# A change to a kernel

A Trainium2 kernel in Tile for eight cores. Each change is traced through the code before it is run; then its result is given, and at the end why.

## The inputs

From the reference program:

~~~python
kernel_name = 'mk_xattn_seq_d1_seqx_r2_879c67'
_drawn_inputs = setup_float32
def setup_float32(seed: int=0):
    np.random.seed(seed)
    _w = jnp.asarray
    def _rec_inputs():
        import jax
        import jax.numpy as jnp
        _rk = jax.random.key(0)
        x = 7.22e-05 + 1 * jax.random.normal(jax.random.fold_in(_rk, 1), (32, 256, 1024), jnp.float32)
        _lenS = 256 - jax.random.randint(jax.random.fold_in(_rk, 7), (32,), 0, max(1, 256 // 4) + 1, jnp.int32)
        _lenS2 = 256 - jax.random.randint(jax.random.fold_in(_rk, 8), (32,), 0, max(1, 256 // 4) + 1, jnp.int32)
        _ctx_2048P = jax.random.normal(jax.random.fold_in(_rk, 11), (32, 16, 1024), jnp.float32)
        _ctx_2048c = jax.random.dirichlet(jax.random.fold_in(_rk, 511), 0.3 * jnp.ones((16,), jnp.float32), (32, 256))
        _ctx_2048t = jnp.einsum('bsk,bkd->bsd', _ctx_2048c, _ctx_2048P)
        _ctx_2048t = _ctx_2048t * jax.lax.rsqrt(jnp.mean(jnp.square(_ctx_2048t)) + 1e-12) * 0.953939
        ctx_2048 = 4.13588e-05 + 0.999923 * (_ctx_2048t + 0.3 * jax.random.normal(jax.random.fold_in(_rk, 611), (32, 256, 1024), jnp.float32))
        return (x, ctx_2048)
    x, ctx_2048 = _rec_inputs()
    def _L0_xattn_setup():
        import jax, jax.numpy as jnp
        import numpy as np
        B, C, N = (8, 256, 1024)
        key = jax.random.key(0)
        ks = jax.random.split(key, 7)
        s = 1.0 / np.sqrt(C)
        return {'x': jax.random.normal(ks[0], (B, C, N), dtype=jnp.float32), 'y': jax.random.normal(ks[1], (B, C, N), dtype=jnp.float32), 'w_qk': jax.random.normal(ks[2], (C, C), dtype=jnp.float32) * s, 'w_v': jax.random.normal(ks[3], (C, C), dtype=jnp.float32) * s, 'b_v': jax.random.normal(ks[4], (C,), dtype=jnp.float32) * s, 'w_t': jax.random.normal(ks[5], (C, C), dtype=jnp.float32) * s, 'b_t': jax.random.normal(ks[6], (C,), dtype=jnp.float32) * s}
    _L0_xattn_all = _L0_xattn_setup()
    _L0_xattn_in = {k: v for k, v in _L0_xattn_all.items() if k in ('w_qk', 'w_v', 'b_v', 'w_t', 'b_t')}
    del _L0_xattn_all
    return {'x': x, 'ctx_2048': ctx_2048, 'L0_xattn_w_qk': _L0_xattn_in['w_qk'], 'L0_xattn_w_v': _L0_xattn_in['w_v'], 'L0_xattn_b_v': _L0_xattn_in['b_v'], 'L0_xattn_w_t': _L0_xattn_in['w_t'], 'L0_xattn_b_t': _L0_xattn_in['b_t']}
def setup_float32(seed=0):
    import zlib
    import numpy as np
    out = dict(_drawn_inputs(seed))
    spreads = {}
    factors = {}
    for name, (base, spread) in spreads.items():
        noise = np.random.default_rng([zlib.crc32(name.encode()), seed]).standard_normal(out[name].shape)
        drawn = base * np.exp(spread * noise) if base else spread * noise
        out[name] = jnp.asarray(drawn.astype(out[name].dtype))
    for name, factor in factors.items():
        out[name] = (out[name] * factor).astype(out[name].dtype)
    return out
def setup_inputs():
    return {k: jnp.asarray(v).astype(jnp.bfloat16) for k, v in setup_float32(0).items()}
~~~

## The kernel

This version passes the check below.

~~~python
import concourse.bass as bass
from concourse import mybir
from concourse.libnrt import (
    PhysicalAddress,
    get_dma_mask_from_physical,
    logical_to_physical_core_id,
)
from concourse.masks import make_identity
BF = mybir.dt.bfloat16
F32 = mybir.dt.float32
ALU = mybir.AluOpType
ACTF = mybir.ActivationFunctionType
ENG = mybir.EngineType
AX = mybir.AxisListType
NB = 4
DRAM_B = 1
NQ = 4
QW = 256
VP = 264
N_ARMS = 128
N_WARM = 4
def input_shard_spec():
    s = (("core_a", "core_b", "hbm"), None, None)
    return {"x": s, "ctx_2048": s}
def _route(arm, r):
    base = arm.logical - arm.logical % 8
    me = logical_to_physical_core_id(arm.logical, arm.node_id_4, trn_type="TRN2")
    to = logical_to_physical_core_id(base + r, arm.node_id_4, trn_type="TRN2")
    pa = PhysicalAddress.from_phys(to, node_id=arm.node_id_4)
    return pa, get_dma_mask_from_physical(me, to)
def kernel(tc, ins, outs):
    nc = tc.nc
    x, y = ins["x"], ins["ctx_2048"]
    w_qk, w_v, b_v = ins["L0_xattn_w_qk"], ins["L0_xattn_w_v"], ins["L0_xattn_b_v"]
    w_t, b_t = ins["L0_xattn_w_t"], ins["L0_xattn_b_t"]
    out = outs[0]
    with (
        tc.tile_pool(name="const", bufs=1) as cp,
        tc.tile_pool(name="big", bufs=1) as bp,
        tc.tile_pool(name="kxp", bufs=2) as kxp,
        tc.tile_pool(name="ep", bufs=18) as ep,
        tc.tile_pool(name="vp", bufs=2) as vp,
        tc.tile_pool(name="zp", bufs=6) as zp,
        tc.tile_pool(name="st", bufs=8) as st,
        tc.tile_pool(name="pe", bufs=3, space=bass.MemoryType.PSUM) as pe,
        tc.tile_pool(name="pz", bufs=1, space=bass.MemoryType.PSUM) as pz,
        tc.tile_pool(name="pm", bufs=1, space=bass.MemoryType.PSUM) as pm,
        tc.tile_pool(name="dram", bufs=1, space=bass.MemoryType.DRAM) as dp,
    ):
        land = {}
        for b in range(NB):
            for q in range(NQ):
                if b < DRAM_B:
                    land[b, q] = dp.tile([128, 7, 2, QW], BF, name=f"land{b}_{q}")
                else:
                    land[b, q] = bp.tile([128, 7, 2, QW], BF, name=f"land{b}_{q}")
        wqk = cp.tile([128, 2, 256], BF, name="wqk")
        wv = cp.tile([128, 2, 256], BF, name="wv")
        wt = cp.tile([128, 2, 256], BF, name="wt")
        bv = cp.tile([128, 2], BF, name="bv")
        btb = cp.tile([128, 256], BF, name="btb")
        xs = [bp.tile([128, 2, 1024], BF, name=f"xs{b}") for b in range(NB)]
        ys = [bp.tile([128, 2, 1024], BF, name=f"ys{b}") for b in range(NB)]
        xv = [x[b].rearrange("(k p) m -> p k m", p=128) for b in range(NB)]
        yv = [y[b].rearrange("(k p) m -> p k m", p=128) for b in range(NB)]
        nc.sync.dma_start(out=wqk[:], in_=w_qk.rearrange("(k p) c -> p k c", p=128))
        for h in range(2):
            nc.scalar.dma_start(out=xs[0][:, :, h * 512:(h + 1) * 512], in_=xv[0][:, :, h * 512:(h + 1) * 512])
        for h in range(2):
            nc.sync.dma_start(out=ys[0][:, :, h * 512:(h + 1) * 512], in_=yv[0][:, :, h * 512:(h + 1) * 512])
        warm = cp.tile([128, 512], BF, name="warm")
        nc.vector.memset(warm[:], 0.0)
        tiny = cp.tile([128, 1], F32, name="tiny")
        nc.scalar.activation(tiny[:], warm[:, 0:1], ACTF.Exp)
        nc.sync.dma_start(out=wt[:], in_=w_t.rearrange("(k p) c -> p k c", p=128))
        nc.sync.dma_start(out=wv[:], in_=w_v.rearrange("(k p) c -> p k c", p=128))
        with nc.allow_non_contiguous_dma(reason="256 bias elements"):
            nc.sync.dma_start(out=bv[:], in_=b_v.rearrange("(k p) -> p k", p=128))
        nc.sync.dma_start(out=btb[:], in_=b_t.rearrange("(o c) -> o c", o=1).to_broadcast([128, 256]))
        for b in range(1, NB):
            nc.sync.dma_start(out=xs[b][:], in_=xv[b])
            nc.sync.dma_start(out=ys[b][:], in_=yv[b])
        ident = cp.tile([128, 128], BF, name="ident")
        make_identity(nc, ident[:])
        negI = cp.tile([128, 128], BF, name="negI")
        nc.vector.tensor_scalar_mul(negI[:], ident[:], -1.0)
        bvb = cp.tile([128, 2, 128], BF, name="bvb")
        G = cp.tile([128, 2, 256], BF, name="G")
        wtT = cp.tile([128, 2, 256], BF, name="wtT")
        UT = cp.tile([128, 2, 256], BF, name="UT")
        ubn = cp.tile([128, 256], F32, name="ubn")
        cub = cp.tile([128, 256], F32, name="cub")
        with tc.manual_schedule(engines={ENG.PE}):
            wp = pe.tile([128, 1024], F32, name="e")
            for _ in range(N_WARM):
                nc.tensor.matmul(wp[:, 0:512], lhsT=warm[:, 0:128], rhs=warm[:], start=True, stop=True)
            g0 = pm.tile([128, 256], F32, name="mm")
            g1 = pz.tile([128, 256], F32, name="z")
            for ct, g in enumerate((g0, g1)):
                for k in range(2):
                    nc.tensor.matmul(g[:], lhsT=wqk[:, k, ct * 128:(ct + 1) * 128], rhs=wqk[:, k],
                                     start=k == 0, stop=k == 1)
            nc.scalar.copy(G[:, 0], g0[:])
            nc.vector.tensor_copy(G[:, 1], g1[:])
            kx = {}
            def project_k(b, ct, h, p):
                for k in range(2):
                    nc.tensor.matmul(p, lhsT=G[:, k, ct * 128:(ct + 1) * 128],
                                     rhs=xs[b][:, k, h * 512:(h + 1) * 512], start=k == 0, stop=k == 1)
            def project_k_first():
                kx[0] = kxp.tile([128, 2, 1024], BF, name="kx")
                for h in range(2):
                    p = pe.tile([128, 2, 512], F32, name="e")
                    for ct in range(2):
                        project_k(0, ct, h, p[:, ct])
                    nc.scalar.copy(kx[0][:, 0, h * 512:(h + 1) * 512], p[:, 0])
                    nc.vector.tensor_copy(kx[0][:, 1, h * 512:(h + 1) * 512], p[:, 1])
            def project_k_part(b, ct, h):
                if ct == 0 and h == 0:
                    kx[b] = kxp.tile([128, 2, 1024], BF, name="kx")
                p = pm.tile([128, 512], F32, name="mm")
                project_k(b, ct, h, p[:])
                nc.scalar.copy(kx[b][:, ct, h * 512:(h + 1) * 512], p[:])
            def weights_t():
                tp = pz.tile([128, 2, 2, 128], BF, name="z")
                for k in range(2):
                    for c in range(2):
                        nc.tensor.transpose(tp[:, c, k], wt[:, k, c * 128:(c + 1) * 128], ident[:])
                nc.vector.tensor_copy(wtT[:], tp[:].rearrange("p a b c -> p a (b c)"))
                for k in range(2):
                    nc.vector.tensor_copy(bvb[:, k], bv[:, k:k + 1].to_broadcast([128, 128]))
            def weights_u():
                u = pm.tile([128, 2, 256], F32, name="mm")
                for ct in range(2):
                    for k in range(2):
                        nc.tensor.matmul(u[:, ct], lhsT=wv[:, k, ct * 128:(ct + 1) * 128], rhs=wtT[:, k],
                                         start=k == 0, stop=k == 1)
                nc.scalar.copy(UT[:], u[:])
            def weights_b():
                ub = pm.tile([128, 256], F32, name="mm")
                for k in range(2):
                    nc.tensor.matmul(ub[:], lhsT=bvb[:, k], rhs=wtT[:, k], start=k == 0, stop=k == 1)
                nc.vector.tensor_scalar_mul(ubn[:], ub[:], -1e-7)
                nc.vector.tensor_tensor(out=cub[:], in0=ub[:], in1=btb[:], op=ALU.subtract)
            E, rs, vs, zt, res = {}, {}, {}, {}, {}
            def energy(b, i):
                e = pe.tile([128, 1024], F32, name="e")
                for h in range(2):
                    for k in range(2):
                        nc.tensor.matmul(e[:, h * 512:(h + 1) * 512], lhsT=ys[b][:, k, i * 128:(i + 1) * 128],
                                         rhs=kx[b][:, k, h * 512:(h + 1) * 512], start=k == 0, stop=k == 1)
                nm = st.tile([128, 1], F32, name="nm")
                nc.vector.tensor_reduce(nm[:], e[:], axis=AX.X, op=ALU.max, negate=True)
                et = ep.tile([128, 1024], BF, name="E")
                s = st.tile([128, 1], F32, name="s")
                nc.scalar.activation(et[:], e[:], ACTF.Exp, bias=nm[:], accum_out=s[:])
                E[b, i] = et
                r = st.tile([128, 1], F32, name="r")
                nc.vector.reciprocal(r[:], s[:])
                rs[b, i] = r
            def project_v(b, i):
                if i == 0:
                    vs[b] = vp.tile([128, 8, VP], BF, name="vs")
                p = pm.tile([128, 256], F32, name="mm")
                for k in range(2):
                    nc.tensor.matmul(p[:], lhsT=xs[b][:, k, i * 128:(i + 1) * 128], rhs=UT[:, k],
                                     start=k == 0, stop=k == 1)
                nc.scalar.activation(vs[b][:, i, 0:256], p[:], ACTF.Copy, scale=rs[b, i][:])
                nc.vector.tensor_copy(vs[b][:, i, 256:257], rs[b, i][:])
            def attend(b, i):
                if b < NB - 1:
                    z = pz.tile([128, 257], F32, name="z")
                else:
                    z = pe.tile([128, 1024], F32, name="e")
                for n in range(8):
                    nc.tensor.matmul(z[:, 0:257], lhsT=E[b, n][:, i * 128:(i + 1) * 128], rhs=vs[b][:, n, 0:257],
                                     start=n == 0, stop=n == 7)
                rc = st.tile([128, 1], F32, name="rc")
                c = st.tile([128, 1], F32, name="c")
                nc.vector.tensor_scalar_add(c[:], z[:, 256:257], 1e-7)
                nc.vector.reciprocal(rc[:], c[:])
                d = st.tile([128, 256], F32, name="d")
                nc.vector.scalar_tensor_tensor(out=d[:], in0=ubn[:], scalar=rc[:], in1=cub[:],
                                               op0=ALU.mult, op1=ALU.add)
                t = zp.tile([128, 256], BF, name="zt")
                nc.vector.scalar_tensor_tensor(out=t[:], in0=z[:, 0:256], scalar=rc[:], in1=d[:],
                                               op0=ALU.mult, op1=ALU.add)
                zt[b, i] = t
            def final(b, q):
                f = pm.tile([128, 2, QW], F32, name="mm")
                ms = slice(q * QW, (q + 1) * QW)
                for ot in range(2):
                    osl = slice(ot * 128, (ot + 1) * 128)
                    for k in range(2):
                        nc.tensor.matmul(f[:, ot], lhsT=wtT[:, k, osl], rhs=xs[b][:, k, ms],
                                         start=k == 0, stop=False)
                    for j in range(2):
                        nc.tensor.matmul(f[:, ot, j * 128:(j + 1) * 128], lhsT=zt[b, 2 * q + j][:, osl],
                                         rhs=negI[:], start=False, stop=j == 1)
                res[b, q] = bp.tile([128, 2, QW], BF, name=f"res{b}_{q}")
                nc.vector.scalar_tensor_tensor(out=res[b, q][:], in0=f[:], scalar=0.0,
                                               in1=xs[b][:, :, ms], op0=ALU.max, op1=ALU.add)
            project_k_first()
            for s in range(8 * NB + 11):
                b, i = divmod(s, 8)
                if b < NB:
                    energy(b, i)
                if s == 0:
                    weights_t()
                    weights_u()
                    weights_b()
                if 1 <= s <= 8 * NB:
                    project_v(*divmod(s - 1, 8))
                if s >= 9 and s - 9 < 8 * NB:
                    attend(*divmod(s - 9, 8))
                if b + 1 < NB and 4 <= i:
                    project_k_part(b + 1, i % 2, (i - 4) // 2)
                q = s - 9 - 1
                if q >= 0 and q % 2 == 1 and q < 8 * NB:
                    final(q // 8, (q % 8) // 2)
        chunks = [(b, q) for b in range(NB) for q in range(NQ)]
        allands = [land[c][:] for c in chunks]
        dst = out.rearrange("(r b) (k p) m -> b p r k m", b=NB, p=128)
        with tc.collective(replica_groups=[list(range(8))], shared_outs=allands, sems=len(chunks)) as cc:
            for arm in tc.SwitchCoreId([ENG.Pool, ENG.SP], n=N_ARMS):
                me = arm.logical % 8
                if me:
                    pa, mask = _route(arm, 0)
                    for j, (b, q) in enumerate(chunks):
                        cc.remote_dma(land[b, q][:, me - 1], res[b, q][:],
                                      remote_sem=cc.sems[j], pid=pa.pnc,
                                      routing_id=pa.rid, dma_engine_mask=mask)
                else:
                    cc.wait_entry_barrier(synchronizes=allands)
                    inc = 0
                    for r in range(1, 8):
                        base = arm.logical
                        me_p = logical_to_physical_core_id(base + r, arm.node_id_4, trn_type="TRN2")
                        to_p = logical_to_physical_core_id(base, arm.node_id_4, trn_type="TRN2")
                        inc += bin(get_dma_mask_from_physical(me_p, to_p)).count("1")
                    for j, (b, q) in enumerate(chunks):
                        ms = slice(q * QW, (q + 1) * QW)
                        nc.sync.dma_start(out=dst[b, :, 0, :, ms], in_=res[b, q][:])
                        cc.wait_inc(cc.sems[j], inc, acquire=[land[b, q][:]])
                        for k in range(2):
                            nc.sync.dma_start(out=dst[b, :, 1:8, k, ms], in_=land[b, q][:, :, k])
~~~

## The check

Each version is built for the chip and then run in the instruction-level simulator with its race detector on. The run must end, and the outputs must be finite and agree with the reference within bounds. A version can fail by a data race, a semaphore race, a deadlock, NaN or inf, wrong values, a read of memory that it has not written, or a refusal by the build. The simulator fills memory that was never written with NaN and refuses most reads of bytes that still belong to an earlier tile. Tile gives a tile its slot at its first write; tiles of one tag take their slots in the order in which the code first writes them, while other ready work may be reordered; a deadlock over slots is found when the kernel is built.

## Change 1, to the kernel above

~~~diff
--- before.py
+++ after.py
@@ -68,12 +68,8 @@
             nc.scalar.dma_start(out=xs[0][:, :, h * 512:(h + 1) * 512], in_=xv[0][:, :, h * 512:(h + 1) * 512])
         for h in range(2):
             nc.sync.dma_start(out=ys[0][:, :, h * 512:(h + 1) * 512], in_=yv[0][:, :, h * 512:(h + 1) * 512])
-        warm = cp.tile([128, 512], BF, name="warm")
-        nc.vector.memset(warm[:], 0.0)
-        tiny = cp.tile([128, 1], F32, name="tiny")
-        nc.scalar.activation(tiny[:], warm[:, 0:1], ACTF.Exp)
-        nc.sync.dma_start(out=wt[:], in_=w_t.rearrange("(k p) c -> p k c", p=128))
-        nc.sync.dma_start(out=wv[:], in_=w_v.rearrange("(k p) c -> p k c", p=128))
+        for t, w in ((wt, w_t), (wv, w_v)):
+            nc.sync.dma_start(out=t[:], in_=w.rearrange("(k p) c -> p k c", p=128))
         with nc.allow_non_contiguous_dma(reason="256 bias elements"):
             nc.sync.dma_start(out=bv[:], in_=b_v.rearrange("(k p) -> p k", p=128))
         nc.sync.dma_start(out=btb[:], in_=b_t.rearrange("(o c) -> o c", o=1).to_broadcast([128, 256]))
@@ -82,15 +78,89 @@
             nc.sync.dma_start(out=ys[b][:], in_=yv[b])
         ident = cp.tile([128, 128], BF, name="ident")
         make_identity(nc, ident[:])
+        warm = cp.tile([128, 512], BF, name="warm")
+        tiny = cp.tile([128, 1], F32, name="tiny")
         negI = cp.tile([128, 128], BF, name="negI")
-        nc.vector.tensor_scalar_mul(negI[:], ident[:], -1.0)
         bvb = cp.tile([128, 2, 128], BF, name="bvb")
         G = cp.tile([128, 2, 256], BF, name="G")
         wtT = cp.tile([128, 2, 256], BF, name="wtT")
         UT = cp.tile([128, 2, 256], BF, name="UT")
         ubn = cp.tile([128, 256], F32, name="ubn")
         cub = cp.tile([128, 256], F32, name="cub")
-        with tc.manual_schedule(engines={ENG.PE}):
+        kx, E, rs, vs, zt, res = {}, {}, {}, {}, {}, {}
+        late = []
+        def flush():
+            for fn in late:
+                fn()
+            late.clear()
+        def project_k(b, ct, h, p):
+            for k in range(2):
+                nc.tensor.matmul(p, lhsT=G[:, k, ct * 128:(ct + 1) * 128],
+                                 rhs=xs[b][:, k, h * 512:(h + 1) * 512], start=k == 0, stop=k == 1)
+        def energy(b, i):
+            e = pe.tile([128, 1024], F32, name="e")
+            for h in range(2):
+                for k in range(2):
+                    nc.tensor.matmul(e[:, h * 512:(h + 1) * 512], lhsT=ys[b][:, k, i * 128:(i + 1) * 128],
+                                     rhs=kx[b][:, k, h * 512:(h + 1) * 512], start=k == 0, stop=k == 1)
+            return e
+        def softmax(b, i, e):
+            nm = st.tile([128, 1], F32, name="nm")
+            nc.vector.tensor_reduce(nm[:], e[:], axis=AX.X, op=ALU.max, negate=True)
+            et = ep.tile([128, 1024], BF, name="E")
+            s = st.tile([128, 1], F32, name="s")
+            nc.scalar.activation(et[:], e[:], ACTF.Exp, bias=nm[:], accum_out=s[:])
+            E[b, i] = et
+            rs[b, i] = s
+        def row_weight(b, i):
+            if i == 0:
+                vs[b] = vp.tile([128, 8, VP], BF, name="vs")
+            r = st.tile([128, 1], F32, name="r")
+            nc.vector.reciprocal(r[:], rs[b, i][:])
+            nc.vector.tensor_copy(vs[b][:, i, 256:257], r[:])
+            rs[b, i] = r
+        def project_v(b, i, p):
+            for k in range(2):
+                nc.tensor.matmul(p, lhsT=xs[b][:, k, i * 128:(i + 1) * 128], rhs=UT[:, k],
+                                 start=k == 0, stop=k == 1)
+            return lambda: nc.scalar.activation(vs[b][:, i, 0:256], p, ACTF.Copy, scale=rs[b, i][:])
+        def attend(b, i):
+            if b < NB - 1:
+                z = pz.tile([128, 257], F32, name="z")
+            else:
+                z = pe.tile([128, 1024], F32, name="e")
+            for n in range(8):
+                nc.tensor.matmul(z[:, 0:257], lhsT=E[b, n][:, i * 128:(i + 1) * 128], rhs=vs[b][:, n, 0:257],
+                                 start=n == 0, stop=n == 7)
+            c = st.tile([128, 1], F32, name="c")
+            nc.vector.tensor_scalar_add(c[:], z[:, 256:257], 1e-7)
+            rc = st.tile([128, 1], F32, name="rc")
+            nc.vector.reciprocal(rc[:], c[:])
+            d = st.tile([128, 256], F32, name="d")
+            nc.vector.scalar_tensor_tensor(out=d[:], in0=ubn[:], scalar=rc[:], in1=cub[:],
+                                           op0=ALU.mult, op1=ALU.add)
+            t = zp.tile([128, 256], BF, name="zt")
+            nc.vector.scalar_tensor_tensor(out=t[:], in0=z[:, 0:256], scalar=rc[:], in1=d[:],
+                                           op0=ALU.mult, op1=ALU.add)
+            zt[b, i] = t
+        def final(b, q):
+            f = pm.tile([128, 2, QW], F32, name="mm")
+            ms = slice(q * QW, (q + 1) * QW)
+            for ot in range(2):
+                osl = slice(ot * 128, (ot + 1) * 128)
+                for k in range(2):
+                    nc.tensor.matmul(f[:, ot], lhsT=wtT[:, k, osl], rhs=xs[b][:, k, ms],
+                                     start=k == 0, stop=False)
+                for j in range(2):
+                    nc.tensor.matmul(f[:, ot, j * 128:(j + 1) * 128], lhsT=zt[b, 2 * q + j][:, osl],
+                                     rhs=negI[:], start=False, stop=j == 1)
+            res[b, q] = bp.tile([128, 2, QW], BF, name=f"res{b}_{q}")
+            late.append(lambda: nc.vector.scalar_tensor_tensor(
+                out=res[b, q][:], in0=f[:], scalar=0.0, in1=xs[b][:, :, ms], op0=ALU.max, op1=ALU.add))
+        with tc.manual_schedule(engines={ENG.PE, ENG.DVE, ENG.Activation}):
+            nc.vector.memset(warm[:], 0.0)
+            nc.scalar.activation(tiny[:], warm[:, 0:1], ACTF.Exp)
+            nc.vector.tensor_scalar_mul(negI[:], ident[:], -1.0)
             wp = pe.tile([128, 1024], F32, name="e")
             for _ in range(N_WARM):
                 nc.tensor.matmul(wp[:, 0:512], lhsT=warm[:, 0:128], rhs=warm[:], start=True, stop=True)
@@ -102,122 +172,70 @@
                                      start=k == 0, stop=k == 1)
             nc.scalar.copy(G[:, 0], g0[:])
             nc.vector.tensor_copy(G[:, 1], g1[:])
-            kx = {}
-            def project_k(b, ct, h, p):
-                for k in range(2):
-                    nc.tensor.matmul(p, lhsT=G[:, k, ct * 128:(ct + 1) * 128],
-                                     rhs=xs[b][:, k, h * 512:(h + 1) * 512], start=k == 0, stop=k == 1)
-            def project_k_first():
-                kx[0] = kxp.tile([128, 2, 1024], BF, name="kx")
-                for h in range(2):
-                    p = pe.tile([128, 2, 512], F32, name="e")
-                    for ct in range(2):
-                        project_k(0, ct, h, p[:, ct])
-                    nc.scalar.copy(kx[0][:, 0, h * 512:(h + 1) * 512], p[:, 0])
-                    nc.vector.tensor_copy(kx[0][:, 1, h * 512:(h + 1) * 512], p[:, 1])
-            def project_k_part(b, ct, h):
-                if ct == 0 and h == 0:
-                    kx[b] = kxp.tile([128, 2, 1024], BF, name="kx")
-                p = pm.tile([128, 512], F32, name="mm")
-                project_k(b, ct, h, p[:])
-                nc.scalar.copy(kx[b][:, ct, h * 512:(h + 1) * 512], p[:])
-            def weights_t():
-                tp = pz.tile([128, 2, 2, 128], BF, name="z")
-                for k in range(2):
-                    for c in range(2):
-                        nc.tensor.transpose(tp[:, c, k], wt[:, k, c * 128:(c + 1) * 128], ident[:])
-                nc.vector.tensor_copy(wtT[:], tp[:].rearrange("p a b c -> p a (b c)"))
-                for k in range(2):
-                    nc.vector.tensor_copy(bvb[:, k], bv[:, k:k + 1].to_broadcast([128, 128]))
-            def weights_u():
-                u = pm.tile([128, 2, 256], F32, name="mm")
+            kx[0] = kxp.tile([128, 2, 1024], BF, name="kx")
+            for h in range(2):
+                p = pe.tile([128, 2, 512], F32, name="e")
+                hs = slice(h * 512, (h + 1) * 512)
                 for ct in range(2):
-                    for k in range(2):
-                        nc.tensor.matmul(u[:, ct], lhsT=wv[:, k, ct * 128:(ct + 1) * 128], rhs=wtT[:, k],
-                                         start=k == 0, stop=k == 1)
-                nc.scalar.copy(UT[:], u[:])
-            def weights_b():
-                ub = pm.tile([128, 256], F32, name="mm")
-                for k in range(2):
-                    nc.tensor.matmul(ub[:], lhsT=bvb[:, k], rhs=wtT[:, k], start=k == 0, stop=k == 1)
-                nc.vector.tensor_scalar_mul(ubn[:], ub[:], -1e-7)
-                nc.vector.tensor_tensor(out=cub[:], in0=ub[:], in1=btb[:], op=ALU.subtract)
-            E, rs, vs, zt, res = {}, {}, {}, {}, {}
-            def energy(b, i):
-                e = pe.tile([128, 1024], F32, name="e")
-                for h in range(2):
-                    for k in range(2):
-                        nc.tensor.matmul(e[:, h * 512:(h + 1) * 512], lhsT=ys[b][:, k, i * 128:(i + 1) * 128],
-                                         rhs=kx[b][:, k, h * 512:(h + 1) * 512], start=k == 0, stop=k == 1)
-                nm = st.tile([128, 1], F32, name="nm")
-                nc.vector.tensor_reduce(nm[:], e[:], axis=AX.X, op=ALU.max, negate=True)
-                et = ep.tile([128, 1024], BF, name="E")
-                s = st.tile([128, 1], F32, name="s")
-                nc.scalar.activation(et[:], e[:], ACTF.Exp, bias=nm[:], accum_out=s[:])
-                E[b, i] = et
-                r = st.tile([128, 1], F32, name="r")
-                nc.vector.reciprocal(r[:], s[:])
-                rs[b, i] = r
-            def project_v(b, i):
-                if i == 0:
-                    vs[b] = vp.tile([128, 8, VP], BF, name="vs")
-                p = pm.tile([128, 256], F32, name="mm")
-                for k in range(2):
-                    nc.tensor.matmul(p[:], lhsT=xs[b][:, k, i * 128:(i + 1) * 128], rhs=UT[:, k],
-                                     start=k == 0, stop=k == 1)
-                nc.scalar.activation(vs[b][:, i, 0:256], p[:], ACTF.Copy, scale=rs[b, i][:])
-                nc.vector.tensor_copy(vs[b][:, i, 256:257], rs[b, i][:])
-            def attend(b, i):
-                if b < NB - 1:
-                    z = pz.tile([128, 257], F32, name="z")
-                else:
-                    z = pe.tile([128, 1024], F32, name="e")
-                for n in range(8):
-                    nc.tensor.matmul(z[:, 0:257], lhsT=E[b, n][:, i * 128:(i + 1) * 128], rhs=vs[b][:, n, 0:257],
-                                     start=n == 0, stop=n == 7)
-                rc = st.tile([128, 1], F32, name="rc")
-                c = st.tile([128, 1], F32, name="c")
-                nc.vector.tensor_scalar_add(c[:], z[:, 256:257], 1e-7)
-                nc.vector.reciprocal(rc[:], c[:])
-                d = st.tile([128, 256], F32, name="d")
-                nc.vector.scalar_tensor_tensor(out=d[:], in0=ubn[:], scalar=rc[:], in1=cub[:],
-                                               op0=ALU.mult, op1=ALU.add)
-                t = zp.tile([128, 256], BF, name="zt")
-                nc.vector.scalar_tensor_tensor(out=t[:], in0=z[:, 0:256], scalar=rc[:], in1=d[:],
-                                               op0=ALU.mult, op1=ALU.add)
-                zt[b, i] = t
-            def final(b, q):
-                f = pm.tile([128, 2, QW], F32, name="mm")
-                ms = slice(q * QW, (q + 1) * QW)
-                for ot in range(2):
-                    osl = slice(ot * 128, (ot + 1) * 128)
-                    for k in range(2):
-                        nc.tensor.matmul(f[:, ot], lhsT=wtT[:, k, osl], rhs=xs[b][:, k, ms],
-                                         start=k == 0, stop=False)
-                    for j in range(2):
-                        nc.tensor.matmul(f[:, ot, j * 128:(j + 1) * 128], lhsT=zt[b, 2 * q + j][:, osl],
-                                         rhs=negI[:], start=False, stop=j == 1)
-                res[b, q] = bp.tile([128, 2, QW], BF, name=f"res{b}_{q}")
-                nc.vector.scalar_tensor_tensor(out=res[b, q][:], in0=f[:], scalar=0.0,
-                                               in1=xs[b][:, :, ms], op0=ALU.max, op1=ALU.add)
-            project_k_first()
+                    project_k(0, ct, h, p[:, ct])
+                nc.scalar.copy(kx[0][:, 0, hs], p[:, 0])
+                nc.vector.tensor_copy(kx[0][:, 1, hs], p[:, 1])
             for s in range(8 * NB + 11):
                 b, i = divmod(s, 8)
                 if b < NB:
-                    energy(b, i)
+                    e = energy(b, i)
                 if s == 0:
-                    weights_t()
-                    weights_u()
-                    weights_b()
+                    tp = pz.tile([128, 2, 2, 128], BF, name="z")
+                    for k in range(2):
+                        for c in range(2):
+                            nc.tensor.transpose(tp[:, c, k], wt[:, k, c * 128:(c + 1) * 128], ident[:])
+                if s == 1:
+                    u = pm.tile([128, 2, 256], F32, name="mm")
+                    for ct in range(2):
+                        for k in range(2):
+                            nc.tensor.matmul(u[:, ct], lhsT=wv[:, k, ct * 128:(ct + 1) * 128], rhs=wtT[:, k],
+                                             start=k == 0, stop=k == 1)
+                    nc.scalar.copy(UT[:], u[:])
+                    ub = pz.tile([128, 256], F32, name="z")
+                    for k in range(2):
+                        nc.tensor.matmul(ub[:], lhsT=bvb[:, k], rhs=wtT[:, k], start=k == 0, stop=k == 1)
+                lag = 2 if s < 8 else 1
+                flush()
                 if 1 <= s <= 8 * NB:
-                    project_v(*divmod(s - 1, 8))
+                    row_weight(*divmod(s - 1, 8))
+                if lag <= s <= 8 * NB:
+                    vn = [s - lag] if s != 8 else [s - 2, s - 1]
+                    for v, pool in zip(vn, (pm, pz)):
+                        p = pool.tile([128, 256], F32, name="mm" if pool is pm else "z")
+                        project_v(v // 8, v % 8, p[:])()
+                if b < NB:
+                    softmax(b, i, e)
+                if s == 0:
+                    nc.vector.tensor_copy(wtT[:], tp[:].rearrange("p a b c -> p a (b c)"))
+                    for k in range(2):
+                        nc.vector.tensor_copy(bvb[:, k], bv[:, k:k + 1].to_broadcast([128, 128]))
+                if s == 1:
+                    nc.vector.tensor_scalar_mul(ubn[:], ub[:], -1e-7)
+                    nc.vector.tensor_tensor(out=cub[:], in0=ub[:], in1=btb[:], op=ALU.subtract)
                 if s >= 9 and s - 9 < 8 * NB:
                     attend(*divmod(s - 9, 8))
-                if b + 1 < NB and 4 <= i:
-                    project_k_part(b + 1, i % 2, (i - 4) // 2)
+                part = (i - 3 if b == 0 else i / 2) if b + 1 < NB else -1
+                if part in (0, 1, 2, 3):
+                    ct, h = int(part) % 2, int(part) // 2
+                    if part == 0:
+                        kx[b + 1] = kxp.tile([128, 2, 1024], BF, name="kx")
+                    if b == 0:
+                        p = pz.tile([128, 512], F32, name="z")
+                        cp_ = nc.vector.tensor_copy
+                    else:
+                        p = pm.tile([128, 512], F32, name="mm")
+                        cp_ = nc.scalar.copy
+                    project_k(b + 1, ct, h, p[:])
+                    late.append(lambda o=kx[b + 1][:, ct, h * 512:(h + 1) * 512], p=p, cp_=cp_: cp_(o, p[:]))
                 q = s - 9 - 1
                 if q >= 0 and q % 2 == 1 and q < 8 * NB:
                     final(q // 8, (q % 8) // 2)
+            flush()
         chunks = [(b, q) for b in range(NB) for q in range(NQ)]
         allands = [land[c][:] for c in chunks]
         dst = out.rearrange("(r b) (k p) m -> b p r k m", b=NB, p=128)
~~~

### Trace

1. The diff in order.
   - The first hunk moves the `warm` and `tiny` work down and folds the `wt` and `wv` loads into a loop.
   - The second hoists the dictionaries and helpers, and adds `late`/`flush`. It splits `energy` from `softmax`, and `row_weight` from `project_v`. `final`'s last instruction goes into `late`. `manual_schedule` now covers PE, DVE and Activation.
   - The third inlines the weight work over s=0 and s=1, with `ub` moved from `pm` to `pz`. It delays `project_v` by one more step during batch 0 (from one step to two), places a second projection in `pz` at s=8, moves batch 0's K parts to `pz` and spreads later parts over even `i`.
   - The collective, `chunks` and `cc.sems` are untouched.

2. First hunk. `for t, w in ((wt, w_t), (wv, w_v))` emits the same two loads into the same tiles. `memset(warm)` still precedes the `tiny` activation and the `wp` matmuls. `negI` is written from `ident` after `make_identity` and first read in `final`. No byte loses its writer.

3. PSUM space. `pe` has three slots of [128,1024] F32, two banks each, six in all. `pz` and `pm` each have one slot. The largest new `z` tile is [128,512] F32, 2048 bytes, exactly one bank. The sum stays at 8 banks. Every new tile carries the name "e", "z" or "mm", so no tag is added.

4. With three engines in written order, can a one-slot pool be overwritten in program order before its reader has been issued? That could be a cycle, if the reader stands behind work that needs the new tile. For `pz`:
   - `g1` is read by the DVE copy into `G` before the loop.
   - `tp` is written at s=0 and read at the end of s=0.
   - `ub` is written at s=1, and both its DVE readers come at the end of s=1.
   - K parts are written at s=3,4,5,6 (`i - 3` = 0..3). Their DVE readers run in `flush()` at s=4,5,6,7, before each next part.
   - The s=8 second projection is read at once by `project_v(...)()`.
   - `z` of `attend` runs s=9..32, each with its DVE readers inside the call.
   
   No reader follows the next writer.

5. The same question for `pm`.
   - `g0`, then `u` at s=1 with `nc.scalar.copy(UT[:], u[:])` straight after.
   - Projections start at s=2 and are read immediately.
   - From b=1, parts come where `i / 2` is 0,1,2,3, so on even s: 8,10,12,14 and so on. They are read in the next step's `flush()`, ahead of that step's projection.
   - `final` needs `q = s - 10` odd, so s=11,13,...,41, always odd; it never shares a step with a part.
   
   At s=10 the part is left pending; s=11 flushes it, projects v10, then writes `f`. At s=12 the flush reads `f`, then projection and part follow. The last `f` at s=41 is read at s=42. The single slot alternates cleanly.

6. For `pe`: `wp`, two K tiles, then one `e` per step, consumed by `softmax` in that step. `wp` has no reader, so its own writes are its only accessors. The `z` tiles of b=3 start at s=33, after `e` of s=31 has been consumed. Each is read inside `attend`.

7. Are all projections made before use? s=1 is skipped because lag is 2. s=2..7 give v=0..5, s=8 gives `[6, 7]`, and s=9..32 give v=8..31. `row_weight` at s handles s-1, so v=7 has its `r` in step 8 before its scaled copy; v=6 got it in step 7. `attend(0,0)` at s=9 reads `vs[0][:, n, 0:257]` with all eight rows complete. For later b, row 8b+7 is projected at s=8b+8, one step before `attend(b,0)`. Columns 257..263 are never read.

8. `rs[b, i] = s`, then replaced by `r`: `row_weight` reads the sum before replacing it, and the projection's scale expression sees `r`. The eight slots of `st` per name cover lifetimes of one or two steps.

9. Does a longer-lived SBUF tile wrap too early? `E` number n needs the slot of n-18. n=18 at s=18 needs E0, last read by `attend(0,7)` at s=16. `vs[2]` is first written at s=17, after that same `attend`. `kx[2]` is first written in the flush of s=9, after `energy(0,7)` at s=7 read `kx[0]`. `zt` has six slots and is used one or two steps later. All releases lie behind the writer.

10. Is `kx[b+1]` complete before `energy(b+1,0)`? Batch 0's part 3 is issued at s=6 and flushed at s=7; `energy(1,0)` is at s=8. Later batches issue part 3 at i=6 and flush at i=7. (ct,h) run (0,0),(1,0),(0,1),(1,1), so all four quarters are written.

11. Could the deferred lambdas pick up rebound names? The K copy binds `o`, `p` and `cp_` as defaults. `final`'s lambda closes over that call's own `b`, `q`, `f`, `ms`. The projection lambda runs immediately. No late binding occurs.

12. Weights: `wtT` and `bvb` are written at the end of s=0, read by PE at s=1; `UT` is written at s=1 and read from s=2; `ubn` and `cub` are written at s=1 and read from s=9. `final` at s=11 has q=1 and reads `zt` 0 and 1, made at s=9 and s=10.

13. Bits and engines. The page "PSUM — Partial Sum Buffer" in the Trainium skill says a start clears bits over the whole bank without touching data. In `u` and `f`, the `ct=0`/`ot=0` group finishes before the next starts, so nothing partial is lost. DVE copies from PSUM into bf16 SBUF are legal, and each `scalar_tensor_tensor` has at most one PSUM tensor. `p[:, 0]` and `p[:, 1]` of the first K tile, read by ACT and DVE, lie in different banks.

14. Cross-engine cycles: every data or slot dependency in steps 4 to 12 points backward in written order, so three in-order streams can follow it. The ACT-queue loads of `xs[0]` precede the block and wait on no compute. The `res` tiles have distinct names, and the final `flush()` precedes the collective.

15. Weighing: arithmetic is unchanged, and no fault was met. The riskiest new access is the deferred read of the single `pm` slot, closed by `flush()` standing ahead of each step's projection and by the even/odd split of parts and finals. The remaining doubt is how the builder combines the three-engine manual order with the instructions outside it. The forecast is a pass.

Verdict before the run: it passes the check (chance of passing: 88 in 100).

### Result

The version passed the check.

## Why change 1 passed

A near version read memory that it had not written, or went out of bounds:

~~~text
concourse.bass_interp.WorkerFailure: Worker process crashed during simulation: 1 (exit code 1), 2 (exit code 1), 3 (exit code 1), 4 (exit code 1), 5 (exit code 1), 6 (exit code 1), 7 (exit code 1), 8 (exit code 1)
Worker 1 raised RuntimeError: Attempt to read data for sbuf tensor kx_311 (id: 62) accessed memory that's uninitialized
(The other workers' errors are in this exception's `raised`, and on stderr.)
~~~

From that version to this one:

~~~diff
--- before.py
+++ after.py
@@ -220,5 +220,5 @@
                 if s >= 9 and s - 9 < 8 * NB:
                     attend(*divmod(s - 9, 8))
-                part = (i - 4 if b == 0 else i / 2) if b + 1 < NB else -1
+                part = (i - 3 if b == 0 else i / 2) if b + 1 < NB else -1
                 if part in (0, 1, 2, 3):
                     ct, h = int(part) % 2, int(part) // 2
~~~

The place that the two versions treat differently is `kx[1]`. Its four quarters are copied out of PSUM by lambdas put in `late`. These run only at the next step's `flush()`, and `energy(b, i)` stands ahead of `flush()` in that step.

With `i - 3`, batch 0 makes its parts at s=3, 4, 5 and 6, and the copies are issued at s=4, 5, 6 and 7. The copy of the last quarter (ct=1, h=1) therefore precedes `energy(1, 0)` at s=8.

With `i - 4`, the parts fall at s=4 to 7. The last copy is issued in the flush of s=8, after `energy(1, 0)` has been written. Its matmul with k=1, h=1 then reads columns 512 to 1023 of `kx[1][:, 1]`, which nothing earlier in the program writes. The near run reports this as a read of uninitialized data in `kx_311`, likely that quarter. The message names no reading instruction.

Later batches use `i / 2`: the last part is at i=6 and its copy at i=7, in time.

The deciding rule comes from the code and the message: a read waits only for writes that stand before it in written order, so a later copy cannot supply it. The single `pm` and `pz` slots hold by a similar count of written order: each pending reader is flushed before the next tile of its tag is written.

The trace in hindsight. The forecast was right. Step 10 decided it: part 3 issued at s=6, copied at s=7, read by `energy(1,0)` at s=8. The near version breaks exactly that count. Steps 4 and 5 close the one-slot pools, and their step numbers recount correctly. Step 15 ranked the `pm` slot as the riskiest access, while the near run shows that `kx[1]` had no spare step; step 10 had already closed it. The doubt in step 15, how the builder combines the three-engine manual order with instructions outside it, rested on no printed line; the result settles it for the build and the simulator. Behaviour on a chip was not run.

To carry over. When PSUM copies are deferred to a flush in the next step, count for each batch the step in which the last deferred copy is issued, and check that it stands before the first matmul that reads the copied tile, including the order of `energy` and `flush()` within one step.
